# A change to a kernel

A Trainium2 kernel in Tile for eight cores. Each change is traced through the code before it is run; then its result is given, and at the end why.

## The inputs

From the reference program:

~~~python
kernel_name = 'mk_xattn_seq_d1_seqx_r4_28c815'
~~~

The reference program's inputs, by name, type and shape, before any split over the cores:

~~~text
x: bfloat16 [128, 128, 256]
ctx_1024: bfloat16 [128, 128, 256]
L0_xattn_Wq: bfloat16 [256, 256]
L0_xattn_bq: bfloat16 [256]
L0_xattn_Wk: bfloat16 [256, 256]
L0_xattn_bk: bfloat16 [256]
L0_xattn_Wv: bfloat16 [256, 256]
L0_xattn_bv: bfloat16 [256]
L0_xattn_Wo: bfloat16 [256, 256]
L0_xattn_bo: bfloat16 [256]
L0_xattn_ln1_g: bfloat16 [256]
L0_xattn_ln1_b: bfloat16 [256]
L0_xattn_W1: bfloat16 [256, 1024]
L0_xattn_b1: bfloat16 [1024]
L0_xattn_W2: bfloat16 [1024, 256]
L0_xattn_b2: bfloat16 [256]
L0_xattn_ln2_g: bfloat16 [256]
L0_xattn_ln2_b: bfloat16 [256]
~~~

## The kernel

This version passes the check below.

~~~python
import numpy as np
import concourse.bass as bass
import concourse.tile as tile
from concourse import mybir
from concourse.libnrt import CoreAddress, get_dma_mask_from_physical, logical_to_physical_core_id
from concourse.masks import make_identity
F32 = mybir.dt.float32
BF = mybir.dt.bfloat16
I32 = mybir.dt.int32
ACT = mybir.ActivationFunctionType
OP = mybir.AluOpType
ET = mybir.EngineType
EPS = 1e-5
SHIFT = -12.0
P_ = "L0_xattn_"
NB = 16
PBLK = [(0, 2), (2, 2), (4, 4), (8, 4), (12, 4)]
FBLK = [(0, 2), (2, 2), (4, 2), (6, 2), (8, 2), (10, 2), (12, 2), (14, 1), (15, 1)]
CHUNKS = [(0, 2), (2, 2), (4, 2), (6, 2), (8, 2), (10, 2), (12, 2), (14, 1), (15, 1)]
def input_shard_spec():
    ax = ("core_a", "core_b", "hbm")
    return {"x": (ax, None, None), "ctx_1024": (ax, None, None)}
def _peer(arm, rank):
    base = arm.logical - arm.logical % 8
    return CoreAddress.from_physical(logical_to_physical_core_id(base + rank, arm.node_id_4)), \
        logical_to_physical_core_id(base + rank, arm.node_id_4)
LOADS = dict(c0=3.6, wk=3.9, x0=4.4, wq=4.8, prow=4.9, wv=5.2, c1=5.6, x1=6.0, wo=6.4, bob=6.6, c2=7.4, x2=8.2, w1=9.8,
             w2=11.4, c3=12.6, x3=13.4, c4=14.2, x4=15.0)
class _Slot:
    def __init__(self, pool):
        self.pool, self.idx, self.users, self.tile = pool, None, [], None
    @property
    def tag(self):
        return f"{self.pool}{self.idx}"
class _Task:
    def __init__(self, name, eng, prio, fn, deps, slots):
        self.name, self.eng, self.prio, self.fn = name, eng, prio, fn
        self.deps = [d for d in deps if d is not None]
        self.slots = slots
        self.start = self.end = None
        self.on = None
class _Graph:
    LAT = 0.16
    SELF = {"pe": 0.0, "act": 0.14, "dve": 0.13, "pool": 0.11}
    WAIT = 0.04
    def __init__(self, pools):
        self.tasks, self.free = [], {p: [0.0] * n for p, n in pools.items()}
    def slot(self, pool):
        return _Slot(pool)
    def add(self, name, eng, prio, fn, deps=(), slots=()):
        t = _Task(name, eng, prio, fn, list(deps), list(slots))
        for s in t.slots:
            s.users.append(t)
        self.tasks.append(t)
        return t
    def at(self, time):
        t = _Task("load", {}, 0, None, [], [])
        t.start = t.end = time
        t.on = "dma"
        return t
    def run(self, cold=11.0):
        busy = {"pe": 0.0, "act": 0.0, "dve": 0.0, "pool": 0.0}
        todo, order = list(self.tasks), []
        while todo:
            best = {}
            for t in todo:
                if any(d.end is None for d in t.deps):
                    continue
                ready, ok = 0.0, True
                for s in t.slots:
                    if s.idx is None:
                        m = min(self.free[s.pool])
                        if m == float("inf"):
                            ok = False
                            break
                        ready = max(ready, m)
                if not ok:
                    continue
                for e in t.eng:
                    r = ready
                    for d in t.deps:
                        r = max(r, d.end + (self.SELF[e] if d.on == e else self.LAT))
                    r = max(r, busy[e])
                    key = (r + self.WAIT * t.prio, t.prio)
                    if e not in best or key < best[e][0]:
                        best[e] = (key, r, t)
            assert best, "schedule stuck"
            e = min(best, key=lambda q: best[q][1])
            _, r, t = best[e]
            dur = t.eng[e] * (1.7 if e == "pe" and r < cold else 1.0)
            t.start, t.end, t.on = r, r + dur, e
            busy[e] = t.end
            for s in t.slots:
                if s.idx is None:
                    f = self.free[s.pool]
                    s.idx = f.index(min(f))
                    f[s.idx] = float("inf")
                if all(u.end is not None for u in s.users):
                    self.free[s.pool][s.idx] = max(u.end for u in s.users) + self.LAT
            todo.remove(t)
            order.append(t)
        return order
def kernel(tc, ins, outs):
    nc = tc.nc
    out = outs[0]
    x, c = ins["x"], ins["ctx_1024"]
    W = {k: ins[P_ + k] for k in ("Wq", "bq", "Wk", "bk", "Wv", "bv", "Wo", "bo", "ln1_g", "ln1_b",
                                  "W1", "b1", "W2", "b2", "ln2_g", "ln2_b")}
    from contextlib import ExitStack
    with ExitStack() as st:
        cons = st.enter_context(tc.sbuf_pool(name="cons", bufs=1))
        wk = st.enter_context(tc.sbuf_pool(name="wk", bufs=1))
        ps = st.enter_context(tc.psum_pool(name="ps", bufs=1))
        wq = cons.tile([128, 2, 256], BF, name="wq")
        wkk = cons.tile([128, 2, 256], BF, name="wkk")
        wv = cons.tile([128, 2, 256], BF, name="wv")
        wo = cons.tile([128, 2, 256], BF, name="wo")
        w1 = cons.tile([128, 2, 1024], BF, name="w1")
        w2 = cons.tile([128, 8, 256], BF, name="w2")
        xs = [cons.tile([128, n, 256], BF, name=f"xs{i}") for i, (s, n) in enumerate(PBLK)]
        cs = [cons.tile([128, n, 256], BF, name=f"cs{i}") for i, (s, n) in enumerate(PBLK)]
        prow = cons.tile([16, 128], BF, name="prow")
        bob = cons.tile([128, 256], BF, name="bob")
        g2b = cons.tile([128, 256], BF, name="g2b")
        b2b = cons.tile([128, 256], BF, name="b2b")
        b2l = cons.tile([128, 256], BF, name="b2l")
        nc.vector.memset(b2l[:], 0.0)
        def ldc(i):
            s, n = PBLK[i]
            nc.sync.dma_start(out=cs[i][:], in_=c[s:s + n].rearrange("b s d -> s b d"))
        def ldx(i):
            s, n = PBLK[i]
            nc.sync.dma_start(out=xs[i][:], in_=x[s:s + n].rearrange("b s d -> s b d"))
        def ldw(t, n):
            nc.sync.dma_start(out=t[:], in_=W[n].rearrange("(t p) n -> p t n", p=128))
        ldc(0)
        ldw(wkk, "Wk")
        ldx(0)
        ldw(wq, "Wq")
        ldw(wv, "Wv")
        r = 0
        rows = {}
        for n, k in (("bq", 2), ("bv", 2), ("ln1_g", 2), ("ln1_b", 2), ("b1", 8)):
            nc.scalar.dma_start(out=prow[r:r + k, :], in_=W[n].rearrange("(t p) -> t p", p=128))
            rows[n] = r
            r += k
        ldc(1)
        ldx(1)
        ldw(wo, "Wo")
        nc.sync.dma_start(out=bob[:], in_=W["bo"].rearrange("(o n) -> o n", o=1).broadcast_to([128, 256]))
        ldc(2)
        ldx(2)
        ldw(w1, "W1")
        ldw(w2, "W2")
        nc.sync.dma_start(out=b2l[0:1, :], in_=W["ln1_b"].rearrange("(o n) -> o n", o=1))
        nc.sync.dma_start(out=b2l[1:2, :], in_=W["b2"].rearrange("(o n) -> o n", o=1))
        nc.sync.dma_start(out=g2b[:], in_=W["ln2_g"].rearrange("(o n) -> o n", o=1).broadcast_to([128, 256]))
        nc.sync.dma_start(out=b2b[:], in_=W["ln2_b"].rearrange("(o n) -> o n", o=1).broadcast_to([128, 256]))
        ldc(3)
        ldx(3)
        ldc(4)
        ldx(4)
        nc.scalar.preload_act_table_set("natural_log_exp_and_others")
        ident = cons.tile([128, 128], BF, name="ident")
        make_identity(nc, ident[:])
        pidx = cons.tile([128, 1], I32, name="pidx")
        nc.gpsimd.iota(pidx[:], pattern=[[0, 1]], base=0, channel_multiplier=1)
        pbit = cons.tile([128, 1], I32, name="pbit")
        nc.vector.tensor_scalar(pbit[:], pidx[:], 16, None, OP.bitwise_and, OP.bypass)
        me = cons.tile([128, 1], F32, name="me")
        mo = cons.tile([128, 1], F32, name="mo")
        nc.vector.tensor_scalar(me[:], pbit[:], 0, None, OP.is_equal, OP.bypass)
        nc.vector.tensor_scalar(mo[:], pbit[:], 0, None, OP.not_equal, OP.bypass)
        ones2 = cons.tile([128, 128], BF, name="ones2")
        nc.vector.memset(ones2[:], 0.0)
        nc.vector.memset(ones2[0:2, :], 1.0)
        onez = cons.tile([128, 128], BF, name="onez")
        nc.vector.memset(onez[:], 1.0)
        nc.vector.memset(onez[:, 0:1], 0.0)
        epst = cons.tile([128, 1], F32, name="epst")
        nc.vector.memset(epst[:], EPS)
        shift = cons.tile([128, 1], F32, name="shift")
        nc.vector.memset(shift[:], SHIFT)
        vx = cons.tile([128, NB, 16, 17], BF, name="vx")
        nc.gpsimd.memset(vx[:, :, :, 16:17], 1.0)
        rsum = cons.tile([128, NB, 16], F32, name="rsum")
        pc = cons.tile([128, 16], F32, name="pc")
        pcb = cons.tile([128, 16], BF, name="pcb")
        bq = pc[:, rows["bq"]:rows["bq"] + 2]
        bv = pc[:, rows["bv"]:rows["bv"] + 2]
        g1 = pc[:, rows["ln1_g"]:rows["ln1_g"] + 2]
        fb1r = pc[:, rows["b1"]:rows["b1"] + 8]
        fb1 = cons.tile([128, 8], F32, name="fb1")
        dg = cons.tile([128, 2, 128], BF, name="dg")
        bvl = cons.tile([128, 2, 128], BF, name="bvl")
        boz = cons.tile([128, 256], BF, name="boz")
        recv = [cons.tile([128, 7, n * 256], BF, name=f"recv{i}") for i, (s, n) in enumerate(CHUNKS)]
        ysend = [cons.tile([128, n, 256], BF, name=f"ysend{i}") for i, (s, n) in enumerate(CHUNKS)]
        chunk_of = {b: (i, b - s) for i, (s, n) in enumerate(CHUNKS) for b in range(s, s + n)}
        pblk_of = {b: (i, b - s) for i, (s, n) in enumerate(PBLK) for b in range(s, s + n)}
        fblk_of = {b: (i, b - s) for i, (s, n) in enumerate(FBLK) for b in range(s, s + n)}
        cc = st.enter_context(tc.collective(replica_groups=[list(range(8))],
                                            shared_outs=[t[:] for t in recv], sems=len(CHUNKS)))
        gr = _Graph({"mm": 4, "s": 2, "e": 6, "cT": 2, "xT": 2, "ke": 3, "ko": 3, "q": 3, "xb": 6, "cx": 3, "ct": 3,
                     "z": 3, "sm": 8, "xh": 3, "x1T": 8, "h": 2, "yh": 4})
        C = 1 / 1950.0
        def A_(n, ptr=0):
            return (n + 61) / 1200.0 + 0.094 * ptr
        def V_(n, ptr=0, x=1):
            return (n / x + 62) / 960.0 + 0.06 * ptr
        def mm(slot, shape, dt, name):
            slot.tile = ps.tile(shape, dt, name=name, tag=slot.tag)
            return slot.tile
        def sb(slot, shape, dt, name):
            if slot.tile is None:
                slot.tile = wk.tile(shape, dt, name=name, tag=slot.tag)
            return slot.tile
        def evac(eng, dst, src_):
            if eng == "act":
                nc.scalar.copy(dst, src_)
            else:
                nc.vector.tensor_copy(dst, src_)
        L = {n: gr.at(t) for n, t in LOADS.items()}
        m = gr.slot("mm")
        def f_pc(e, m=m):
            p = mm(m, [128, 32], BF, "pcp")
            nc.tensor.transpose(p[:, 0:16], prow[:], ident[0:16, 0:16])
        def f_pc2(e, m=m):
            nc.vector.tensor_copy(pc[:], m.tile[:, 0:16])
        def f_pc3(e, m=m):
            nc.vector.tensor_copy(pcb[:], m.tile[:, 0:16])
        t_pc = gr.add("pc", {"pe": 0.06}, -3.9, f_pc, [L["prow"]], [m])
        t_pc2 = gr.add("pc2", {"dve": 0.08}, -3.9, f_pc2, [t_pc], [m])
        t_pc3 = gr.add("pc3", {"dve": 0.08}, -0.9, f_pc3, [t_pc], [m])
        def f_bvl(e):
            for k in range(2):
                nc.vector.tensor_scalar(bvl[:, k, :], onez[:], bv[:, k:k + 1], None, OP.mult, OP.bypass)
        m = gr.slot("mm")
        def f_bo(e, m=m):
            p = mm(m, [128, 256], F32, "pbo")
            for k in range(2):
                nc.tensor.matmul(p[:], bvl[:, k, :], wo[:, k, :], start=k == 0, stop=k == 1)
        def f_bo2(e, m=m):
            nc.vector.tensor_tensor(boz[:], m.tile[:], bob[:], OP.add)
        t = gr.add("bvl", {"dve": 0.4}, -0.7, f_bvl, [t_pc2])
        t = gr.add("bo", {"pe": 512 * C}, -0.6, f_bo, [t, L["wo"]], [m])
        t_boz = gr.add("bo2", {"dve": V_(256)}, -0.5, f_bo2, [t, L["bob"]], [m])
        m = gr.slot("mm")
        def f_fb(e, m=m):
            p = mm(m, [128, 8], F32, "pb1")
            lb = rows["ln1_b"]
            for f in range(8):
                for k in range(2):
                    nc.tensor.matmul(p[:, f:f + 1], w1[:, k, f * 128:(f + 1) * 128], pcb[:, lb + k:lb + k + 1],
                                     start=k == 0, stop=k == 1)
        def f_fb2(e, m=m):
            nc.vector.tensor_tensor(fb1[:], m.tile[:], fb1r, OP.add)
        def f_dg(e):
            for k in range(2):
                nc.vector.tensor_scalar(dg[:, k, :], ident[:], g1[:, k:k + 1], None, OP.mult, OP.bypass)
        def f_w1(e, k):
            en = nc.vector if e == "dve" else nc.gpsimd
            en.tensor_scalar(w1[:, k, :], w1[:, k, :], g1[:, k:k + 1], None, OP.mult, OP.bypass)
        t = gr.add("fb", {"pe": 0.5}, 1.0, f_fb, [t_pc3, L["w1"]], [m])
        t_ffn = [gr.add("fb2", {"dve": 0.1}, 1.0, f_fb2, [t], [m]), gr.add("dg", {"dve": 0.4}, 1.1, f_dg, [t_pc2])]
        for k in range(2):
            t_ffn.append(gr.add("w1s", {"dve": 0.65}, 1.2, lambda e, k=k: f_w1(e, k), [t, t_pc2]))
        B = [dict() for _ in range(NB)]
        for i, (s0, n) in enumerate(PBLK):
            N = n * 128
            pr = s0 - 2.5
            S_ = {w: gr.slot(w) for w in ("cT", "xT", "ke", "ko", "q")}
            tr = {}
            for wi, (which, src_) in enumerate((("cT", cs[i]), ("xT", xs[i]))):
                for h in range(0, n, 2):
                    w = min(2, n - h)
                    m = gr.slot("mm")
                    def f1(e, m=m, src_=src_, h=h, w=w):
                        p = mm(m, [128, 2, 256], BF, "tp")
                        for j in range(w):
                            for k in range(2):
                                nc.tensor.transpose(p[:, k, j * 128:(j + 1) * 128],
                                                    src_[:, h + j, k * 128:(k + 1) * 128], ident[:])
                    def f2(e, m=m, sl=S_[which], h=h, w=w, which=which):
                        d = sb(sl, [128, 2, 512], BF, which)
                        evac(e, d[:, :, h * 128:(h + w) * 128], m.tile[:, :, 0:w * 128])
                    a = gr.add("tp", {"pe": 256 * w * C}, pr + wi * 0.05, f1, [L[f"{which[0]}{i}"]], [m])
                    tr.setdefault(which, []).append(
                        gr.add("tpe", {"dve": V_(256 * w, 0, 2), "act": A_(256 * w)}, pr + wi * 0.05, f2, [a],
                               [m, S_[which]]))
            kd, qd = [], []
            for t_ in range(2):
                m = gr.slot("mm")
                def f1(e, m=m, t_=t_, sl=S_["cT"], N=N):
                    p = mm(m, [128, 512], F32, "pk")
                    for k in range(2):
                        nc.tensor.matmul(p[:, 0:N], wkk[:, k, t_ * 128:(t_ + 1) * 128], sl.tile[:, k, 0:N],
                                         start=k == 0, stop=k == 1)
                a = gr.add("k", {"pe": 2 * N * C}, pr + 0.1, f1, tr["cT"] + [L["wk"]], [m, S_["cT"]])
                for nm, msk in (("ke", me), ("ko", mo)):
                    def f2(e, m=m, t_=t_, sl=S_[nm], N=N, nm=nm, msk=msk):
                        d = sb(sl, [128, 2, 512], BF, nm)
                        if e == "act":
                            nc.scalar.activation(d[:, t_, 0:N], m.tile[:, 0:N], ACT.Copy, scale=msk[:])
                        else:
                            nc.vector.tensor_scalar(d[:, t_, 0:N], m.tile[:, 0:N], msk[:], None, OP.mult, OP.bypass)
                    kd.append(gr.add("k2", {"dve": V_(N, 1), "act": A_(N, 1)}, pr + 0.1, f2, [a], [m, S_[nm]]))
            for t_ in range(2):
                m = gr.slot("mm")
                def f1(e, m=m, t_=t_, sl=S_["xT"], N=N):
                    p = mm(m, [128, 512], F32, "pq")
                    for k in range(2):
                        nc.tensor.matmul(p[:, 0:N], wq[:, k, t_ * 128:(t_ + 1) * 128], sl.tile[:, k, 0:N],
                                         start=k == 0, stop=k == 1)
                def f2(e, m=m, t_=t_, sl=S_["q"], N=N):
                    d = sb(sl, [128, 2, 512], BF, "q")
                    if e == "act":
                        nc.scalar.activation(d[:, t_, 0:N], m.tile[:, 0:N], ACT.Identity, bias=bq[:, t_:t_ + 1])
                    else:
                        nc.vector.tensor_scalar(d[:, t_, 0:N], m.tile[:, 0:N], bq[:, t_:t_ + 1], None, OP.add,
                                                OP.bypass)
                a = gr.add("q", {"pe": 2 * N * C}, pr + 0.2, f1, tr["xT"] + [L["wq"]], [m, S_["xT"]])
                qd.append(gr.add("q2", {"dve": V_(N, 1), "act": A_(N, 1)}, pr + 0.2, f2, [a, t_pc2], [m, S_["q"]]))
            for h in range(0, n, 2):
                w = min(2, n - h)
                m = gr.slot("mm")
                def f1(e, m=m, h=h, w=w, sl=S_["cT"]):
                    p = mm(m, [128, 2, 256], F32, "pv")
                    for j in range(w):
                        for k in range(2):
                            nc.tensor.matmul(p[:, j], sl.tile[:, k, (h + j) * 128:(h + j + 1) * 128], wv[:, k, :],
                                             start=k == 0, stop=k == 1)
                def f2(e, m=m, b0=s0 + h, w=w):
                    evac(e, vx[:, b0:b0 + w, :, 0:16], m.tile[:, 0:w].rearrange("p b (h e) -> p b h e", h=16))
                a = gr.add("v", {"pe": 512 * w * C}, s0 + h - 1.2, f1, tr["cT"] + [L["wv"]], [m, S_["cT"]])
                a = gr.add("v2", {"dve": V_(256 * w), "act": A_(256 * w)}, s0 + h - 1.2, f2, [a], [m])
                for j in range(w):
                    B[s0 + h + j]["v"] = a
            for j in range(n):
                b = s0 + j
                xb = gr.slot("xb")
                def f(e, xb=xb, j=j, i=i):
                    nc.gpsimd.tensor_tensor(sb(xb, [128, 256], BF, "xb")[:], xs[i][:, j, :], boz[:], OP.add)
                B[b].update(kq=kd + qd, S=S_, xb=xb,
                            txb=gr.add("xb", {"pool": 0.63}, b + 0.3, f, [t_boz, L[f"x{i}"]], [xb]))
        for b in range(NB):
            d = B[b]
            j = pblk_of[b][1]
            o = gr.slot("mm")
            avs = []
            for hf in range(2):
                s_, e_ = gr.slot("s"), gr.slot("e")
                def f_s(e, s_=s_, hf=hf, S_=d["S"], j=j):
                    p = mm(s_, [128, 2, 512], F32, "s")
                    for t_ in range(2):
                        for par in range(2):
                            kk = S_["ke"].tile if par == 0 else S_["ko"].tile
                            for r2 in range(2):
                                rg = hf * 2 + r2
                                nc.tensor.matmul(p[:, r2, (t_ * 2 + par) * 128:(t_ * 2 + par + 1) * 128],
                                                 kk[rg * 32:(rg + 1) * 32, t_, j * 128:(j + 1) * 128],
                                                 S_["q"].tile[rg * 32:(rg + 1) * 32, t_, j * 128:(j + 1) * 128],
                                                 start=True, stop=True, tile_position=(rg * 32, 0))
                def f_e(e, s_=s_, e_=e_):
                    et = sb(e_, [128, 2, 512], BF, "e")
                    nc.scalar.activation(et[:], s_.tile[:], ACT.Exp, bias=shift[:], scale=0.25)
                def f_m(e, e_=e_):
                    v = e_.tile[:].rearrange("p a (h q) -> p (a h) q", q=128)
                    nc.gpsimd.affine_select(out=v, in_=v, pattern=[[0, 8], [1, 128]], compare_op=OP.is_ge, fill=0.0,
                                            base=-1, channel_multiplier=-1)
                def f_av(e, e_=e_, o=o, hf=hf, b=b):
                    if hf == 0:
                        mm(o, [128, 16, 17], F32, "o")
                    for t_ in range(2):
                        for r2 in range(2):
                            for par in range(2):
                                h = t_ * 8 + (hf * 2 + r2) * 2 + par
                                col = (t_ * 2 + par) * 128
                                nc.tensor.matmul(o.tile[:, h, :], e_.tile[:, r2, col:col + 128], vx[:, b, h, :],
                                                 start=True, stop=True)
                ts = gr.add("S", {"pe": 0.35}, b + hf * 0.2, f_s, d["kq"], [s_] + [d["S"][w] for w in ("ke", "ko", "q")])
                te = gr.add("exp", {"act": 1.0}, b + hf * 0.2, f_e, [ts], [s_, e_])
                tm = gr.add("msk", {"pool": 1.035}, b + hf * 0.2, f_m, [te], [e_])
                avs.append(gr.add("AV", {"pe": 0.22}, b + 0.5 + hf * 0.1, f_av, [tm, d["v"]] + avs, [e_, o]))
            cx, ct, z, sm, xh = (gr.slot(w) for w in ("cx", "ct", "z", "sm", "xh"))
            x1 = gr.slot("x1T") if fblk_of[b][1] == 0 else B[b - 1]["x1"]
            d["x1"], d["sm"] = x1, sm
            zp, ctp, xtp = (gr.slot("mm") for _ in range(3))
            fo = fblk_of[b][1] * 128
            def f_n1(e, o=o, b=b):
                nc.vector.tensor_scalar(rsum[:, b, :].rearrange("p (h o) -> p h o", o=1), o.tile[:, :, 16:17], 1e-30,
                                        None, OP.max, OP.bypass)
            def f_n2(e, sm=sm, b=b):
                sb(sm, [128, 32], F32, "sm")
                nc.vector.reciprocal(sm.tile[:, 0:16], rsum[:, b, :])
            def f_n3(e, sm=sm, o=o, cx=cx):
                sb(cx, [128, 16, 16], BF, "cx")
                nc.vector.tensor_tensor(cx.tile[:], o.tile[:, :, 0:16],
                                        sm.tile[:, 0:16].rearrange("p (h o) -> p h o", o=1).broadcast_to([128, 16, 16]),
                                        OP.mult)
            def f_ct(e, cx=cx, ctp=ctp):
                p = mm(ctp, [128, 2, 128], BF, "ctp")
                cxf = cx.tile[:].rearrange("p h e -> p (h e)")
                for k in range(2):
                    nc.tensor.transpose(p[:, k, :], cxf[:, k * 128:(k + 1) * 128], ident[:])
            def f_ct2(e, ctp=ctp, ct=ct):
                evac(e, sb(ct, [128, 2, 128], BF, "ct")[:], ctp.tile[:])
            def f_wo(e, ct=ct, zp=zp):
                p = mm(zp, [128, 256], F32, "zp")
                for k in range(2):
                    nc.tensor.matmul(p[:], ct.tile[:, k, :], wo[:, k, :], start=k == 0, stop=k == 1)
            def f_z(e, zp=zp, z=z, xb=d["xb"]):
                nc.vector.tensor_tensor(sb(z, [128, 256], F32, "z")[:], zp.tile[:], xb.tile[:], OP.add)
            def f_bs(e, z=z, sm=sm):
                nc.vector.bn_stats(sm.tile[:, 16:22], z.tile[:])
            def f_ba(e, sm=sm):
                nc.vector.bn_aggr(sm.tile[:, 22:24], sm.tile[:, 16:22])
            def f_lv(e, sm=sm):
                nc.scalar.activation(sm.tile[:, 24:25], sm.tile[:, 23:24], ACT.Ln, bias=epst[:])
            def f_rs(e, sm=sm):
                nc.scalar.activation(sm.tile[:, 25:26], sm.tile[:, 24:25], ACT.Exp, scale=-0.5)
            def f_xh(e, sm=sm, z=z, xh=xh):
                nc.vector.tensor_scalar(sb(xh, [128, 256], BF, "xh")[:], z.tile[:], sm.tile[:, 22:23],
                                        sm.tile[:, 25:26], OP.subtract, OP.mult)
            def f_x1(e, xh=xh, xtp=xtp):
                p = mm(xtp, [128, 2, 128], BF, "xtp")
                for k in range(2):
                    nc.tensor.transpose(p[:, k, :], xh.tile[:, k * 128:(k + 1) * 128], ident[:])
            def f_x2(e, xtp=xtp, x1=x1, fo=fo):
                evac(e, sb(x1, [128, 2, 512], BF, "x1T")[:, :, fo:fo + 128], xtp.tile[:])
            q = b + 0.6
            t = gr.add("n1", {"dve": 0.081}, q, f_n1, avs, [o])
            t = gr.add("n2", {"dve": 0.169}, q, f_n2, [t], [sm])
            t = gr.add("n3", {"dve": 0.335}, q, f_n3, [t], [sm, o, cx])
            t = gr.add("ct", {"pe": 256 * C}, q + 0.2, f_ct, [t], [cx, ctp])
            t = gr.add("ct2", {"dve": 0.2, "act": 0.264}, q + 0.2, f_ct2, [t], [ctp, ct])
            t = gr.add("wo", {"pe": 512 * C}, q + 0.3, f_wo, [t], [ct, zp])
            t = gr.add("z", {"dve": 0.335}, q + 0.4, f_z, [t, d["txb"]], [zp, z, d["xb"]])
            t = gr.add("bs", {"dve": 0.335}, q + 0.4, f_bs, [t], [z, sm])
            t = gr.add("ba", {"dve": 0.075}, q + 0.4, f_ba, [t], [sm])
            t = gr.add("lv", {"act": 0.19}, q + 0.4, f_lv, [t], [sm])
            t = gr.add("rs", {"act": 0.095}, q + 0.4, f_rs, [t], [sm])
            t = gr.add("xh", {"dve": 0.325}, q + 0.5, f_xh, [t], [sm, z, xh])
            t = gr.add("x1", {"pe": 256 * C}, q + 0.6, f_x1, [t], [xh, xtp])
            d["t_x1"] = gr.add("x2", {"dve": 0.2, "act": 0.264}, q + 0.6, f_x2, [t], [xtp, x1])
        last_in_chunk = {}
        for i, (s0, n) in enumerate(FBLK):
            N = n * 128
            x1, hs = B[s0]["x1"], gr.slot("h")
            xd = [B[s0 + j]["t_x1"] for j in range(n)]
            pr = s0 + n + 0.5
            hd = []
            for f in range(8):
                m = gr.slot("mm")
                def f1(e, m=m, f=f, x1=x1, N=N):
                    p = mm(m, [128, 512], F32, "pf")
                    for k in range(2):
                        nc.tensor.matmul(p[:, 0:N], w1[:, k, f * 128:(f + 1) * 128], x1.tile[:, k, 0:N],
                                         start=k == 0, stop=k == 1)
                def f2(e, m=m, f=f, hs=hs, N=N):
                    ho = sb(hs, [128, 8, 512], BF, "h")[:, f, 0:N]
                    if e == "act":
                        nc.scalar.activation(ho, m.tile[:, 0:N], ACT.Relu, bias=fb1[:, f:f + 1])
                    else:
                        nc.vector.tensor_scalar(ho, m.tile[:, 0:N], fb1[:, f:f + 1], 0.0, OP.add, OP.max)
                a = gr.add("f1", {"pe": 2 * N * C}, pr + f * 0.1, f1, xd + t_ffn, [m, x1])
                hd.append(gr.add("f1e", {"dve": V_(N, 1), "act": A_(N, 1)}, pr + f * 0.1, f2, [a], [m, hs]))
            for j in range(n):
                b = s0 + j
                y, sm, yh, yg = gr.slot("mm"), gr.slot("sm"), gr.slot("yh"), gr.slot("yh")
                q = pr + 1 + j * 0.5
                ci, co = chunk_of[b]
                def f_a(e, y=y, x1=x1, j=j):
                    p = mm(y, [128, 256], F32, "py")
                    nc.tensor.matmul(p[:], ones2[:], b2l[:], start=True, stop=False)
                    for k in range(2):
                        nc.tensor.matmul(p[:, k * 128:(k + 1) * 128], x1.tile[:, k, j * 128:(j + 1) * 128],
                                         dg[:, k, :], start=False, stop=False)
                def f_b(e, f0, f1_, y=y, hs=hs, j=j):
                    for f in range(f0, f1_):
                        nc.tensor.matmul(y.tile[:], hs.tile[:, f, j * 128:(j + 1) * 128], w2[:, f, :], start=False,
                                         stop=f == 7)
                def f_bs(e, y=y, sm=sm):
                    sb(sm, [128, 32], F32, "sm")
                    nc.vector.bn_stats(sm.tile[:, 16:22], y.tile[:])
                def f_ba(e, sm=sm):
                    nc.vector.bn_aggr(sm.tile[:, 22:24], sm.tile[:, 16:22])
                def f_lv(e, sm=sm):
                    nc.scalar.activation(sm.tile[:, 24:25], sm.tile[:, 23:24], ACT.Ln, bias=epst[:])
                def f_rs(e, sm=sm):
                    nc.scalar.activation(sm.tile[:, 25:26], sm.tile[:, 24:25], ACT.Exp, scale=-0.5)
                def f_yh(e, sm=sm, y=y, yh=yh):
                    nc.vector.tensor_scalar(sb(yh, [128, 256], BF, "yh")[:], y.tile[:], sm.tile[:, 22:23],
                                            sm.tile[:, 25:26], OP.subtract, OP.mult)
                def f_yg(e, yh=yh, yg=yg):
                    en = nc.gpsimd if e == "pool" else nc.vector
                    en.tensor_tensor(sb(yg, [128, 256], BF, "yh")[:], yh.tile[:], g2b[:], OP.mult)
                def f_ys(e, yg=yg, ci=ci, co=co):
                    en = nc.gpsimd if e == "pool" else nc.vector
                    en.tensor_tensor(ysend[ci][:, co, :], yg.tile[:], b2b[:], OP.add)
                t = gr.add("f2a", {"pe": 512 * C}, q, f_a, xd + t_ffn + [L["w2"], hd[0]], [y, x1])
                t = gr.add("f2b", {"pe": 1024 * C}, q, lambda e, f=f_b: f(e, 0, 4), [t] + hd[:4], [y, hs])
                t = gr.add("f2c", {"pe": 1024 * C}, q, lambda e, f=f_b: f(e, 4, 8), [t] + hd, [y, hs])
                t = gr.add("ybs", {"dve": 0.335}, q + 0.3, f_bs, [t], [y, sm])
                t = gr.add("yba", {"dve": 0.075}, q + 0.3, f_ba, [t], [sm])
                t = gr.add("ylv", {"act": 0.19}, q + 0.3, f_lv, [t], [sm])
                t = gr.add("yrs", {"act": 0.095}, q + 0.3, f_rs, [t], [sm])
                t = gr.add("yh", {"dve": 0.452}, q + 0.4, f_yh, [t], [sm, y, yh])
                fin = {"pool": 0.625} if b < NB - 4 else {"pool": 0.625, "dve": 0.34}
                t = gr.add("yg", fin, q + 0.5, f_yg, [t], [yh, yg])
                t = gr.add("ys", fin, q + 0.5, f_ys, [t], [yg])
                t.chunk = ci
        def send(i):
            s, n = CHUNKS[i]
            for arm in tc.SwitchCoreId(engines=[ET.Pool, ET.SP], n=128):
                rank = arm.logical % 8
                tgt, tphys = _peer(arm, 0)
                if rank == 0:
                    if i == 0:
                        cc.wait_entry_barrier(synchronizes=[t[:] for t in recv])
                    total = 0
                    for r in range(1, 8):
                        _, ph = _peer(arm, r)
                        total += get_dma_mask_from_physical(ph, tphys).bit_count()
                    nc.sync.dma_start(out=out[s:s + n].rearrange("b s d -> s b d"), in_=ysend[i][:])
                    cc.wait_inc(cc.sems[i], total, acquire=[recv[i][:]])
                    for j in range(n):
                        nc.sync.dma_start(out=out.rearrange("(r b) s d -> s r b d", r=8)[:, 1:8, s + j, :],
                                          in_=recv[i][:, :, j * 256:(j + 1) * 256])
                else:
                    mask = get_dma_mask_from_physical(arm.pa.phys, tphys)
                    cc.remote_dma(recv[i][:, rank - 1, :], ysend[i][:].rearrange("p b d -> p (b d)"),
                                  remote_sem=cc.sems[i], pid=tgt.pnc, routing_id=tgt.rid, dma_engine_mask=mask)
        st.enter_context(tc.manual_schedule(engines={ET.PE, ET.Activation, ET.DVE, ET.Pool}))
        left = [n for s, n in CHUNKS]
        for t in gr.run():
            t.fn(t.on)
            ci = getattr(t, "chunk", None)
            if ci is not None:
                left[ci] -= 1
                if left[ci] == 0:
                    send(ci)
~~~

## The check

Each version is built for the chip and then run in the instruction-level simulator with its race detector on. The run must end, and the outputs must be finite and agree with the reference within bounds. A version can fail by a data race, a semaphore race, a deadlock, NaN or inf, wrong values, a read of memory that it has not written, or a refusal by the build. The simulator fills memory that was never written with NaN and refuses most reads of bytes that still belong to an earlier tile. Tile gives a tile its slot at its first write; tiles of one tag take their slots in the order in which the code first writes them, while other ready work may be reordered; a deadlock over slots is found when the kernel is built.

## Change 1, to the kernel above

~~~diff
--- before.py
+++ after.py
@@ -67,13 +67,16 @@
                 if any(d.end is None for d in t.deps):
                     continue
                 ready, ok = 0.0, True
+                want = {}
                 for s in t.slots:
                     if s.idx is None:
-                        m = min(self.free[s.pool])
-                        if m == float("inf"):
-                            ok = False
-                            break
-                        ready = max(ready, m)
+                        want[s.pool] = want.get(s.pool, 0) + 1
+                for p, n in want.items():
+                    m = sorted(self.free[p])[n - 1]
+                    if m == float("inf"):
+                        ok = False
+                        break
+                    ready = max(ready, m)
                 if not ok:
                     continue
                 for e in t.eng:
@@ -348,19 +351,21 @@
             j = pblk_of[b][1]
             o = gr.slot("mm")
             avs = []
+            ss = [gr.slot("s") for _ in range(2)]
+            def f_s(e, ss=ss, S_=d["S"], j=j):
+                for hf in range(2):
+                    p = mm(ss[hf], [128, 2, 512], F32, "s")
+                for t_ in range(2):
+                    for par in range(2):
+                        kk = S_["ke"].tile if par == 0 else S_["ko"].tile
+                        for rg in range(4):
+                            nc.tensor.matmul(ss[rg // 2].tile[:, rg % 2, (t_ * 2 + par) * 128:(t_ * 2 + par + 1) * 128],
+                                             kk[rg * 32:(rg + 1) * 32, t_, j * 128:(j + 1) * 128],
+                                             S_["q"].tile[rg * 32:(rg + 1) * 32, t_, j * 128:(j + 1) * 128],
+                                             start=True, stop=True, tile_position=(rg * 32, 0))
+            ts = gr.add("S", {"pe": 0.45}, b, f_s, d["kq"], ss + [d["S"][w] for w in ("ke", "ko", "q")])
             for hf in range(2):
-                s_, e_ = gr.slot("s"), gr.slot("e")
-                def f_s(e, s_=s_, hf=hf, S_=d["S"], j=j):
-                    p = mm(s_, [128, 2, 512], F32, "s")
-                    for t_ in range(2):
-                        for par in range(2):
-                            kk = S_["ke"].tile if par == 0 else S_["ko"].tile
-                            for r2 in range(2):
-                                rg = hf * 2 + r2
-                                nc.tensor.matmul(p[:, r2, (t_ * 2 + par) * 128:(t_ * 2 + par + 1) * 128],
-                                                 kk[rg * 32:(rg + 1) * 32, t_, j * 128:(j + 1) * 128],
-                                                 S_["q"].tile[rg * 32:(rg + 1) * 32, t_, j * 128:(j + 1) * 128],
-                                                 start=True, stop=True, tile_position=(rg * 32, 0))
+                s_, e_ = ss[hf], gr.slot("e")
                 def f_e(e, s_=s_, e_=e_):
                     et = sb(e_, [128, 2, 512], BF, "e")
                     nc.scalar.activation(et[:], s_.tile[:], ACT.Exp, bias=shift[:], scale=0.25)
@@ -378,7 +383,6 @@
                                 col = (t_ * 2 + par) * 128
                                 nc.tensor.matmul(o.tile[:, h, :], e_.tile[:, r2, col:col + 128], vx[:, b, h, :],
                                                  start=True, stop=True)
-                ts = gr.add("S", {"pe": 0.35}, b + hf * 0.2, f_s, d["kq"], [s_] + [d["S"][w] for w in ("ke", "ko", "q")])
                 te = gr.add("exp", {"act": 1.0}, b + hf * 0.2, f_e, [ts], [s_, e_])
                 tm = gr.add("msk", {"pool": 1.035}, b + hf * 0.2, f_m, [te], [e_])
                 avs.append(gr.add("AV", {"pe": 0.22}, b + 0.5 + hf * 0.1, f_av, [tm, d["v"]] + avs, [e_, o]))
~~~

### Trace

1. Hunks in order.
 - `_Graph.run`: readiness now counts the unassigned slots per pool in `want` and takes the n-th smallest free time. It touches slot indices for every pool.
 - Before the `hf` loop: `ss` holds two "s" slots, and one `f_s` writes both tiles over `rg` 0..3. It touches tags s0 and s1, four PSUM banks, and the ke, ko and q tiles.
 - In the `hf` loop: the old `f_s` goes, and `s_` becomes `ss[hf]`.
 - The per-half `ts` task goes; one "S" task per block with cost 0.45 and priority `b` replaces two.

2. PSUM space. Tag mm0..3 tiles reach 512 fp32, 2 KiB, which is one bank each and four in all. Each "s" tile `[128, 2, 512]` F32 is 4096 bytes, two banks, and two tags make four. The sum is 8 banks of 8, as before, because the "s" pool size is still 2.

3. Slot check by hand, first block. `free["s"]` is `[0, 0]`. The S task has both `ss` slots unassigned, so `want = {"s": 2}` and `sorted(...)[1]` is 0. Assignment then runs `f.index(min(f))`: ss[0] takes index 0 and that entry becomes inf; ss[1] takes index 1. The release test `all(u.end is not None for u in s.users)` is false for both, since each exp is also a user. If one entry were inf, `sorted` puts it last, `[1]` is inf, and the task is skipped. Without this hunk ss[1] could have landed on an occupied slot; with it, that is closed.

4. Are other tasks misjudged by `want`? The yg task lists `[yh, yg]` from one pool, but `yh` was assigned by the preceding task, so it wants 1. Every other task wants at most one slot of any pool, where `[0]` of the sorted list is the old `min`. The n index stays in range: 2 of 2 for "s".

5. Middle block, b = 5. S waits until exp(4, hf 0) and exp(4, hf 1) have both ended: the slot frees at `max(u.end) + LAT`. In the emitted order S(5) follows both exps, and tags s0 and s1 are reused through `mm(ss[hf], ...)`, which makes new tiles. Tile orders their first writes after the old tiles' readers. If ss[0] took index 1 instead, the code would still follow `slot.tag`, so tile and tag agree.

6. Which bank does each row tile write? The output is `ss[rg // 2].tile[:, rg % 2, col]`. rg 0 goes to ss[0] bank 0, rg 1 to ss[0] bank 1, rg 2 to ss[1] bank 0, rg 3 to ss[1] bank 1. The free size of one `rg % 2` row is 512 fp32, exactly one bank. Columns `(t_*2+par)*128` are 0, 128, 256, 384, ending at 512. The Trainium skill's PSUM page says TensorE writes from different row tiles into one bank and quadrant collide. Here four row tiles have four distinct banks, and the four matmuls in each bank all come from the same row tile.

7. Could a later block put another row tile in the same bank while the earlier one still writes? A swap of indices would put rg 2 where rg 0 was. The exp that read the earlier tile depends on the earlier matmuls, and the new first write waits for that exp. The mm banks are separate from these.

8. Accumulate bits. Each matmul has `start=True, stop=True`, a one-matmul group. A start clears bits over the bank but not data, and no group in these banks is still accumulating. Column 0's data survives the start at column 128.

9. Does the read side still see the right heads? AV uses `h = t_*8 + (hf*2 + r2)*2 + par` with `e_.tile[:, r2, col]`. The e tile is the exp of `ss[hf]`; its row r2 came from rg = hf*2 + r2, matching `rg // 2 = hf` and `rg % 2 = r2`. For hf 1, r2 0: rg 2, ss[1], row 0. The mapping equals the removed code's. All 2 x 512 columns are written: two `rg` per tile times four (t_, par) pairs. Exp reads nothing unwritten.

10. Closures. `f_s` binds `ss`, `S_` and `j` as defaults; its inner `hf` is local, and `p` is simply unused afterwards. `mm` sets `slot.tile` for both before any matmul. `ts` exists before the loop, and each `te` lists it. `s_=ss[hf]` is bound by default in `f_e`. The user lists contain S and one exp per "s" slot, and ke, ko, q gain one S user per block instead of two, which still covers all their reads.

11. Exp of half 0 against matmuls into half 1. ScalarE reads ss[0] banks while TensorE may still write ss[1] banks. Those banks differ, so no collision; the wait of exp on its own writers comes from Tile's tracking of that tile.

12. Could the graph stall at `assert best`? S takes two "s" slots at once, with no partial hold. Exp needs an "e" slot of 6, three blocks' worth. Only one block's scores are live, so "e" slots fill in block pairs; hf 1 of a block is not stranded behind later hf 0 tiles.

13. Can K or q evacuations hold all four mm slots while ke is full? PBLK 3 needs ke from blocks 0 and 1; PBLK 4 needs S(3) done. S(3) needs exps 0..5, which fit the six "e" slots without any AV, so no mm slot is needed. That wait ends.

14. Can yh fill up? Four `yh` tasks could hold all slots while yg waits on Pool. yg for s0 has priority s0 + 4.0, ahead of msk of block s0 + 5, while the fourth yh needs x1 of s0 + 3 and a later FFN. The new exp gap (S must follow both exps, about 0.77 µs per block) slows the feed. Exact times cannot be formed on paper; a small chance of a stall remains here and in the "h" pool.

15. The built order. `gr.run()` returns a topological order in which slot reuse follows the last user. PE, Activation, DVE and Pool are emitted in it, so per-engine order and tile release agree. The remote sends, `left` counts and `cc.sems` are untouched.

16. Operands. Each matmul keeps K = 32 partitions from `rg*32`, `tile_position=(rg*32, 0)` matching the start partition, N = 128, and PSUM fp32 output from partition 0. Every one of these existed before; only the issue order changed.

17. Weighing. The riskiest new access is four row tiles interleaved in the array; `ss[rg // 2].tile[:, rg % 2, ...]` closes it by giving each row tile its own bank. The double slot take is closed by `sorted(self.free[p])[n - 1]`. No printed line leads to a failure; the only residue is a schedule shift in the greedy graph. The forecast is that the version passes.

Verdict before the run: it passes the check (chance of passing: 89 in 100).

### Result

The version passed the check.

## Why change 1 passed

A near version deadlocked:

~~~text
concourse.bass_interp.DeadlockException: Deadlock detected!
Tile s_472 (needed by I-475, InstMatmult from kernel.py::359) is waiting for a slot of tag 's0' of pool 'ps' (bufs=1); all of that tag's slots are held by s_471.
Tile xb_517 (needed by I-518, InstTensorTensor from kernel.py::343) is waiting for a slot of tag 'xb0' of pool 'wk' (bufs=1); all of that tag's slots are held by xb_277.
If the tiles on a line above must be live at the same time, raise bufs= for their tag or give some of them another tag.
Core 0, ins I-476, InstMatmult from kernel.py::359 deadlocked waiting for instruction I-475, InstMatmult from kernel.py::359 to start in instruction I-476
[cut]
~~~

From that version to this one:

~~~diff
--- before.py
+++ after.py
@@ -68,11 +68,14 @@
                     continue
                 ready, ok = 0.0, True
+                want = {}
                 for s in t.slots:
                     if s.idx is None:
-                        m = min(self.free[s.pool])
-                        if m == float("inf"):
-                            ok = False
-                            break
-                        ready = max(ready, m)
+                        want[s.pool] = want.get(s.pool, 0) + 1
+                for p, n in want.items():
+                    m = sorted(self.free[p])[n - 1]
+                    if m == float("inf"):
+                        ok = False
+                        break
+                    ready = max(ready, m)
                 if not ok:
                     continue
~~~

The new `f_s` first-writes two "s" tiles in one task: `for hf in range(2): p = mm(ss[hf], ...)`. Neither can be released until that task's interleaved matmuls and its own exp are done, so the two must get different tags. The deciding rule comes from the code: readiness must count every unassigned slot of a pool before any is taken.

`sorted(self.free[p])[n - 1]` does that. With n = 2 and one entry `inf`, element 1 is `inf` and S is skipped until both slots are free.

The near version took `min(self.free[s.pool])` once per slot without reserving it. After the first half's exp was placed, `free["s"]` could be one finite value at index 0 and `inf` at index 1, and both slots then looked available. Assignment gives ss[0] index 0 and sets it to `inf`; for ss[1], `f.index(min(f))` on two `inf` entries is again 0.

The message shows that outcome: `s_472` waits for tag 's0', held by `s_471`, at an InstMatmult. The two are the halves of one S task: `f_s` alone makes "s" tiles, it makes both before any of its 16 matmuls, and the tile numbers are adjacent. I-475 fits the third of those matmuls, rg 2, the first to write ss[1]. I-476 is deadlocked waiting for I-475 to start; the `xb_517` line is likely a consequence.

Banks are kept apart by `ss[rg // 2].tile[:, rg % 2, ...]`, one bank per row tile, which meets the Trainium skill's PSUM rule on row tiles. No chip run is shown.

The trace in hindsight. The forecast was right. Step 3 decided it, with step 4 showing that only S wants two slots of one pool. Step 3 left the exact collision open: "could have landed on an occupied slot" is, in the near run, likely the slot just given to ss[0].

Step 14's "about 0.77 µs per block" does not hold for every block. 0.16 + 0.45 + 0.16 gives 0.77 only once `r` reaches `cold`; while `r < cold` the matmul time is 0.45 × 1.7 = 0.765 and the gap is 1.085.

The pass settles step 14's doubt for this schedule: the yh and "h" pools did not stall, and `assert best` held. Steps 12 and 13 argued the "e" and mm pools by hand, and the pass agrees. No step rested on left-out lines.

To carry over. When a change makes one task take several slots of one pool in a hand-written slot allocator, check that readiness counts them all together, and work out what the index choice returns when every remaining entry is `inf`.
